# Transformer block: causal linear attention and a group-routed mixture of experts

A Trainium2 kernel in raw Bass, and a series of changes to it. Each change is traced through the code, then its result is given.

The kernel carries 16 batches of 512 tokens through layer norm, causal linear attention, an output projection, a second layer norm, a router and nine feed-forward slots. Each engine runs its own list of entries: `FIRST`, then `STEP` repeated for t = 3 to 15 with a batch lag per entry, then `LAST`. PE fills six PSUM banks and counts `filled`; ACT and DVE empty them and count the `drained` semaphore of the bank, while Pool, among other work, computes low halves and applies weights, and SP moves data. From batch 2 on, queries and keys for `scores` are split into high and low parts (`q_hi`, `q_lo`, `k_hi`, `k_lo`); the first two batches use `kf` and `q_half` directly. The wait values are computed from the lists, so moving an entry changes the order on an engine and can change the counts that others wait for.

## The inputs

The reference program's inputs, by name, type and shape:

~~~text
L0_attn_x: float32 [16, 512, 256]
L0_attn_Wq: float32 [256, 256]
L0_attn_Wk: float32 [256, 256]
L0_attn_Wv: float32 [256, 256]
L0_attn_Wo: float32 [256, 256]
L0_ffn_gate_w: float32 [8, 256]
L0_ffn_correction_bias: float32 [8]
L0_ffn_Wg: float32 [8, 256, 128]
L0_ffn_Wu: float32 [8, 256, 128]
L0_ffn_Wd: float32 [8, 128, 256]
L0_ffn_Wg_s: float32 [256, 128]
L0_ffn_Wu_s: float32 [256, 128]
L0_ffn_Wd_s: float32 [128, 256]
~~~

## The kernel

This version passes the check below. Parts that the changes do not touch are left out, as marked.

~~~python
import concourse.bass as bass
from concourse import mybir
from contextlib import ExitStack
import numpy as np
B, S, D = 16, 512, 256
H, DH = 16, 16
E, FF = 8, 128
GROUPS, TOP_GROUPS, TOP_K = 4, 2, 4
ROUTE_SCALE = 2.5
LN_EPS, ATT_EPS, ROUTE_EPS = 1e-5, 1e-8, 1e-20
P = 128
SUBS = S // P
RG = P // SUBS
KC = D // P
MH = P // DH
PAIRS = H // 2
PER_G = E // GROUPS
SLOTS = E + 1
HALF = SUBS // 2
ET, HR, CW, SM, XB = 3, 3, 4, 8, 2
BANKS = 6
WARM = 16
BEGIN, END = 3, B
STEP = {
# ... lines 25 to 37 left out
    "POOL": """
        split.2.3 weigh.3.3 weigh.4.3 weigh.5.3 rstd2.0.2 split.5.3 split.4.3 split.3.3 rstd1.0.0 weigh.6.3
        take.2.2 take.3.2 weigh.8.3 weigh.7.3 split.8.3 split.6.3 split.7.3 take.1.0 take.0.0 qk.0.0 k_split.0.0 qk.1.0 k_split.1.0
        split.0.2 weigh.2.2 weigh.1.2 split.1.2
        """,
    "DVE": """
        wo.0.2 wo.1.2 ln2_stats.0.2 mask.7.1 mask.5.1 ln2_apply.0.2 blocks.1.2 mask.6.1 mask.4.1 q_split.1.1 ln1_stats.0.0
        gate.6.3 gate.8.3 up.8.3 up.6.3 gate.7.3 state.1.1 blocks.0.0 up.7.3 mask.11.1 mask.8.1 mask.10.1
        mask.9.1 mask.12.1 mask.15.1 mask.14.1 mask.13.1 router.0.2 spread.0.1 route.0.2 gate.0.2 spread.1.1
        gate.1.2 mult.1.1 mult.0.1 rank0.0.2 rank1.0.2 k.0.0 up.0.2 gate.2.2 cum.0.0 q.0.0 up.2.2 k.1.0 up.1.2
        cum.1.0 blocks.2.0 q.1.0 q_split.0.0 result.0.3 mask.0.0 mask.2.0 at.0.1 mask.3.0 den.0.0 mask.1.0 den.1.0
        state.0.0 gate.4.2 at.1.1 gate.3.2 up.4.2 up.3.2 gate.5.2 up.5.2
        """,
    "SP": """
        load_x.0.0 put.1.2 get.1.2 put.0.0 get.0.0 cw_store.0.2 cw_load.1.2 cw_load.0.2 put.2.0 get.2.0
        cw_load.2.2 cw_load.3.2 store.0.3 cw_load.4.2 cw_load.6.2 cw_load.7.2 cw_load.5.2
        """,
}
FIRST = {
# ... lines 57 to 66 left out
    "ACT": """
        piece.0.0 piece.1.0 turn.1.0 turn.0.0 piece.2.0 v.1.0 piece.3.0 k.0.0 piece.4.0 piece.5.0 q.0.0 k.1.0
        q_split.0.0 q.1.0 mask.1.0 v.0.0 mask.3.0 k_turn.0.0 ln1_apply.0.1 mask.7.0 piece.6.0 turn.0.1
        turn.1.1 mask.5.0 q_split.1.0 k_turn.1.0 wide.0.0 mask.9.0 mask.11.0 mask.13.0 piece.7.0 mask.15.0
        k.0.1 q.0.1 wide.1.0 at.0.0 q_split.0.1 q.1.1 mask.1.1 mask.3.1 at.1.0 k.1.1 mask.5.1 mask.7.1
        q_split.1.1 k_turn.1.1 v.1.1 v.0.1 k_turn.0.1 mask.9.1 mask.11.1 piece.8.0 turn.3.0 turn.2.0 mask.13.1
        ln1_apply.0.2 gate.1.0 wide.0.1 mask.15.1 gate.2.0 turn.0.2 gate.0.0 piece.9.0 wide.1.1 route.0.0
        at.0.1 turn.1.2 k.0.2 q.0.2 split.0.0 q_split.0.2 k_split.0.2 k.1.2 at.1.1 v.1.2 k_turn.0.2 v.0.2 q.1.2 k_split.1.2 split.1.0
        gate.3.0 gate.4.0 split.2.0 k_turn.1.2 wide.0.2 gate.5.0 q_split.1.2
        """,
    "POOL": """
        rstd1.0.0 piece.1.0 piece.2.0 piece.3.0 piece.4.0 piece.5.0 rstd1.0.1 qk.0.0 mask.1.0 mask.3.0
        mask.7.0 mask.5.0 qk.1.0 mask.11.0 mask.13.0 mask.9.0 mask.15.0 piece.6.0 at.0.0 piece.7.0 at.1.0
        mask.1.1 qk.0.1 mask.3.1 mask.5.1 rstd2.0.0 mask.9.1 mask.7.1 rstd1.0.2 qk.1.1 piece.8.0 mask.13.1
        mask.11.1 mask.15.1 split.0.0 piece.9.0 weigh.1.0 qk.0.2 k_split.0.2 split.1.0 at.0.1 qk.1.2 k_split.1.2 weigh.2.0 at.1.1
        """,
    "DVE": """
        ln1_stats.0.0 ln1_apply.0.0 piece.0.0 turn.1.0 turn.0.0 ln1_stats.0.1 k.0.0 q.0.0 k.1.0 cum.0.0 q.1.0
        mask.2.0 mask.0.0 mask.4.0 mask.6.0 den.0.0 turn.1.1 turn.0.1 state.0.0 cum.1.0 mask.10.0 mask.8.0
        den.1.0 mask.14.0 spread.0.0 mask.12.0 k.0.1 mult.0.0 q.0.1 state.1.0 spread.1.0 mult.1.0 mask.2.1
        q.1.1 mask.0.1 cum.0.1 wo.0.0 k.1.1 wo.1.0 mask.4.1 ln2_stats.0.0 ln1_stats.0.2 state.0.1
        ln2_apply.0.0 mask.6.1 mask.8.1 mask.10.1 turn.3.0 turn.2.0 state.1.1 cum.1.1 mask.14.1 mask.12.1
        den.0.1 den.1.1 gate.1.0 spread.0.1 turn.0.2 router.0.0 mult.0.1 gate.2.0 gate.0.0 turn.1.2 route.0.0
        rank0.0.0 up.0.0 spread.1.1 rank1.0.0 q.0.2 k.0.2 q_split.0.2 mult.1.1 cum.0.2 up.1.0 k.1.2 cum.1.2 q.1.2 mask.2.2
        mask.3.2 up.2.0 mask.0.2 mask.1.2 den.0.2 gate.4.0 gate.3.0 den.1.2 state.0.2 gate.5.0 up.5.0 up.3.0
        up.4.0
        """,
    "SP": """
        load_x.0.0 consts.0.0 piece.0.0 piece.1.0 piece.2.0 load_x.0.1 piece.3.0 piece.4.0 piece.5.0 piece.6.0
        piece.7.0 load_x.0.2 piece.8.0 piece.9.0 cw_store.0.0 cw_load.3.0 cw_load.0.0 cw_load.2.0 cw_load.1.0
        cw_load.5.0 cw_load.4.0 cw_load.7.0 cw_load.6.0
        """,
}
LAST = {
# ... lines 101 to 122 left out
        weigh.2.14 rstd2.0.15 split.1.14 split.2.14 weigh.3.14 split.3.14 weigh.4.14 weigh.5.14 split.4.14
        split.5.14 take.2.15 weigh.6.14 take.3.15 split.6.14 weigh.8.14 weigh.7.14 split.7.14 split.8.14
        weigh.0.15 weigh.1.15 split.0.15 weigh.2.15 split.1.15 weigh.3.15 split.2.15 split.3.15 weigh.4.15
        weigh.5.15 split.4.15 split.5.15 split.6.15
        """,
    "DVE": """
        wo.0.14 wo.1.14 ln2_stats.0.14 mask.7.15 mask.4.15 mask.5.15 q_split.1.15 ln2_apply.0.14 gate.6.13 blocks.1.14
        mask.6.15 up.6.13 state.1.15 gate.8.13 up.8.13 gate.7.13 up.7.13 mask.8.15 mask.9.15 mask.11.15
        mask.10.15 mask.12.15 mask.13.15 mask.15.15 spread.1.15 router.0.14 spread.0.15 gate.0.14 mask.14.15
        route.0.14 rank0.0.14 rank1.0.14 up.0.14 result.0.13 mult.1.15 mult.0.15 gate.2.14 at.1.15 gate.1.14
        gate.3.14 at.0.15 up.1.14 up.2.14 wo.1.15 wo.0.15 ln2_stats.0.15 up.3.14 ln2_apply.0.15 blocks.1.15
        gate.4.14 gate.5.14 up.4.14 up.5.14 gate.6.14 up.6.14 gate.8.14 gate.7.14 up.8.14 up.7.14 router.0.15
        route.0.15 rank0.0.15 rank1.0.15 gate.1.15 gate.2.15 gate.0.15 up.0.15 up.2.15 up.1.15 result.0.14
# ... lines 136 to 145 left out
BANK = {
# ... lines 147 to 155 left out
BANKED = ("turn", "v", "k", "q", "k_turn", "state", "scores", "o", "wo", "router", "gate", "up")
def entries(text):
    return [(name, int(i), int(n)) for name, i, n in (entry.split(".") for entry in text.split())]
def program(engine):
    step = entries(STEP[engine])
    middle = [(name, i, t - lag) for t in range(BEGIN, END) for name, i, lag in step if 0 <= t - lag < B]
    return entries(FIRST[engine]) + middle + entries(LAST[engine])
def slot_weights(i, b):
    return (i + 1) % SLOTS if b == B - 1 else i
def fills(name, i):
    if name == "scores":
        return [("scores", 4 * i + g) for g in range(4)]
    if name == "values":
        return [("o", i // 2)] if i % 2 == 0 else []
    return [(name, i)] if name in BANKED else []
def nth(engine, names, per=1):
    count, table = 0, {}
    for name, i, b in program(engine):
        if name in names:
            count += per
            table[name, i, b] = count
    return table
def nth_of(engine, name, i, per=1):
    batches = [b for other, j, b in program(engine) if (other, j) == (name, i)]
    return {b: per * (n + 1) for n, b in enumerate(batches)}
def fill_counts():
    count, table = 0, {}
    for name, i, b in program("PE"):
        if name == "scores":
            for g in range(4):
                count += 1
                table["scores", 4 * i + g, b] = count
        elif name in BANKED or name in ("values", "inter"):
            count += 1
            table[name, i, b] = count
    return table
def bank_uses():
    count, table = [0] * BANKS, {}
    for name, i, b in program("PE"):
        for use in fills(name, i):
            count[BANK[use]] += 1
            table[use + (b,)] = count[BANK[use]]
    return table
FILLED, USES = fill_counts(), bank_uses()
TURNED = [{b for name, j, b in program("PE") if (name, j) == part} for part in (("turn", 0), ("turn", 2), ("k_turn", 0))]
def linear_attention_moe(nc, x, w_qkvo, w_gate_up, w_down, w_router, bias, consts, out):
    f32, f32r = mybir.dt.float32, mybir.dt.float32r
    ALU, ACT, AX = mybir.AluOpType, mybir.ActivationFunctionType, mybir.AxisListType
    ctx = ExitStack()
    with ctx:
        def sb(name, shape, dt=f32):
            return ctx.enter_context(nc.sbuf_tensor(name, shape, dt))
        def ps(name, shape):
            return ctx.enter_context(nc.psum_tensor(name, shape, f32))
        def sem(name):
            return ctx.enter_context(nc.semaphore(name))
# ... lines 212 to 251 left out
        def compared(n):
            return compare[:, 0:SUBS * n, 0:2 * n].rearrange("p (s a) (t b) -> p s a t b", s=SUBS, t=2)
# ... lines 254 to 268 left out
        cw_dram = nc.dram_tensor("cw_dram", [2, E, S], f32, kind="Internal").ap()
        x_dram = [nc.dram_tensor(f"x{i}_dram", [2, SUBS * D, P], f32, kind="Internal").ap() for i in (1, 2)]
        k_dram = nc.dram_tensor("k_dram", [2, KC * (SUBS - 1) * P, P], f32, kind="Internal").ap()
# ... lines 272 to 286 left out
        DOWN = nth("PE", ("down",))
# ... lines 288 to 298 left out
        EXPO = nth("ACT", ("k", "q"))
# ... lines 300 to 303 left out
        UNSPLIT = min(b for _, _, b in K_HI)
# ... lines 305 to 326 left out
        GOT = [nth_of("SP", "get", i, 16) for i in range(3)]
# ... lines 328 to 330 left out
        def wait_for(eng, s, value):
            if value > shown.get((id(eng), id(s)), 0):
                eng.wait_ge(s, value)
                shown[id(eng), id(s)] = value
        def wait(eng, s, table, name, i, b):
            if b >= 0:
                wait_for(eng, s, table[name, i, b])
        def wait_filled(eng, name, i, b):
            wait(eng, filled, FILLED, name, i, b)
        def wait_drained(eng, name, i, b):
            if b >= 0:
                wait_for(eng, drained[BANK[name, i]], USES[name, i, b])
        def wait_free(eng, use, b):
            n = USES[use + (b,)] - 1
            if n > 0:
                wait_for(eng, drained[BANK[use]], n)
        def wait_blocks(eng, i, b):
            n = BLOCKED["blocks", i, b] - 1
            if n > 0:
                wait_for(eng, put_done, 64 * n)
            else:
                for j in range(4):
                    wait_filled(eng, "scores", j, UNSPLIT - 1)
        def wait_weighed(eng, i, b):
            if ("weigh", i, b) in WEIGHED:
                wait_for(eng, weighed, WEIGHED["weigh", i, b])
            else:
                wait_for(eng, weighed_dve, WEIGHED_DVE["weigh", i, b])
        def wait_h_lo(eng, i, b):
            if ("split", i, b) in H_LO:
                wait_for(eng, h_lo_done, H_LO["split", i, b])
            else:
                wait_for(eng, h_lo_dve, H_LO_DVE["split", i, b])
        def cw_extra(k):
            return scores[:, k - CW, :, :].rearrange("p a q -> p (a q)")
        def cw_buffer(eng, i, b):
            k = slot_weights(i, b) - 1
            if b == B - 1 and k >= CW:
                wait_for(eng, cw_last[k - CW], 16)
                return cw_extra(k)
            n = E * b + k
            wait_for(eng, cw_loaded[n % CW], 16 * (n // CW + 1))
            return cw_all[:, n % CW, :]
        def wait_at(eng, i, b):
            if b < 0:
                return
            if ("at", i, b) in AT_LO:
                wait_for(eng, at_lo_done, AT_LO["at", i, b])
            else:
                wait_for(eng, at_lo_pool, AT_POOL["at", i, b])
        def wait_normal(eng, which, b):
            for i in (2 * which, 2 * which + 1):
                if b in TURNED[which]:
                    wait_drained(eng, "turn", i, b)
                else:
                    wait_for(eng, taken_lo, TAKEN_LO["take", i, b])
        def slot(b, e, n):
            return divmod(SLOTS * b + e - n, SLOTS)
        GU = 2 * KC * FF
# ... lines 390 to 392 left out
        PIECES = [(w_qkvo[:, kc], 4 * D, wa_hi[:, kc], wa_lo[:, kc]) for kc in range(KC)]
# ... lines 394 to 403 left out
        NP, NS = len(PIECES), len(staging)
        staged = [sem(f"staged{n}") for n in range(NP)]
        GATE_PIECE = [KC + i // 2 for i in range(SLOTS)]
        DOWN_PIECE = [KC + (SLOTS + 1) // 2 + i // 4 for i in range(SLOTS)]
        def wait_split(eng, n):
            if ("piece", n, 0) in SPLIT_DVE:
                wait_for(eng, attn_split, SPLIT_DVE["piece", n, 0])
            else:
                wait_for(eng, split_lo, SPLIT_POOL["piece", n, 0])
# ... lines 413 to 415 left out
            def load_x(b):
                wait_drained(sp, "wo", 0, b - XB)
                wait_drained(sp, "wo", 1, b - XB)
                if b == 0:
                    sp.dma_start(x_in[0][:, 0:HALF, :], x_v[0][:, 0:HALF, :]).then_inc(x_half, 16)
                    sp.dma_start(x_in[0][:, HALF:SUBS, :], x_v[0][:, HALF:SUBS, :]).then_inc(x_loaded[0], 16)
                else:
                    sp.dma_start(x_in[b % XB][:, :, :], x_v[b]).then_inc(x_loaded[b % XB], 16)
# ... lines 424 to 480 left out
        def _(act):
            def weights_high(n):
                _, cols, hi, _ = PIECES[n]
                act.wait_ge(staged[n], 16)
                nc.scalar.activation(hi, staging[n % NS][:, 0:cols], ACT.Copy).then_inc(split_hi, 1)
            act.wait_ge(zeros_set, 1)
            nc.scalar.activation(warm[:, :], power, ACT.Tanh)
            for name, i, b in program("ACT"):
# ... lines 489 to 511 left out
                elif name == "take":
# ... lines 513 to 522 left out
                    nc.scalar.activation(dst[:, i % 2, :].rearrange("p (s n) -> p s n", n=P),
                                         landed[i // 2][:, :, i % 2, :], ACT.Copy).then_inc(taken_hi, 1)
                elif name == "v":
                    if b == 0:
                        act.wait_ge(zeros_set, 2)
                    act.wait_ge(filled, FILLED["v", i, b])
                    for j in range(4):
                        wait_filled(act, "values", j, b - 1)
                    for j in range(2):
                        wait_filled(act, "state", j, b - 1)
                    nc.scalar.activation(v_win[:, 2 * i:2 * i + 2, :, 0:3:2, :]
                                         .rearrange("p s g t d -> p (s g) t d"),
                                         bank[BANK["v", i]][:, :].rearrange("p (g t d) -> p g t d", t=2, d=DH),
                                         ACT.Copy).then_inc(drained[BANK["v", i]], 1)
                elif name in ("k", "q"):
                    e = int(name == "q")
                    act.wait_ge(filled, FILLED[name, i, b])
                    wait_drained(act, name, 1 - i, b if i == 1 else b - 1)
                    nc.scalar.activation(expo[:, e, :], bank[BANK[name, i]][:, :], ACT.Relu, scale=-1.0)\
# ... lines 542 to 545 left out
                elif name == "q_split":
                    act.wait_ge(drained[BANK["q", i]], USES["q", i, b])
                    if b == 0:
                        act.wait_ge(small_in, 48)
                    wait_filled(act, "scores", 11 - 8 * i, b if i == 1 else b - 1)
                    wait_filled(act, "scores", 15 - 8 * i, b if i == 1 else b - 1)
                    dst = q_hi[:, :, :] if ("k_split", i, b) in K_HI else q_half
                    for j in range(2):
                        nc.scalar.activation(dst[:, j, :], qf[:, i, :], ACT.Copy,
                                             scale=cst[:, C_EO + j:C_EO + j + 1]).then_inc(q_half_done, 1)
                elif name == "k_split":
                    act.wait_ge(drained[BANK["k", i]], USES["k", i, b])
                    wait_filled(act, "scores", 8 * i + 3, b - 1)
                    wait_filled(act, "scores", 8 * i + 7, b - 1)
                    nc.scalar.activation(k_hi[:, i, :], kf[:, i, :], ACT.Copy).then_inc(k_hi_done, 1)
                elif name == "k_turn":
                    act.wait_ge(filled, FILLED["k_turn", i, b])
                    wait_filled(act, "state", i, b - 1)
                    nc.scalar.activation(k_tok[:, i, :, :].rearrange("p c d -> p (c d)"),
                                         bank[BANK["k_turn", i]][:, 0:(SUBS - 1) * P], ACT.Copy)\
                        .then_inc(drained[BANK["k_turn", i]], 1)
                elif name == "mask":
                    if b == 0:
                        wait_split(act, KC + 3)
                    act.wait_ge(filled, FILLED["scores", i, b])
                    wait_filled(act, "values", (i // 4 - 2) % 4, b if i >= 8 else b - 1)
                    nc.scalar.activation(scores[:, i % SM, :, :].rearrange("p h q -> p (h q)"),
                                         bank[BANK["scores", i]][:, :], ACT.Copy)\
                        .then_inc(drained[BANK["scores", i]], 1)
                elif name == "wide":
                    act.wait_ge(rden_done, RDEN["den", i, b])
                    nc.scalar.activation(cum[:, i, :].rearrange("p (a d) -> p a d", d=DH),
                                         rden[:, i, :].unsqueeze(2).broadcast_to([P, S // DH, DH]),
                                         ACT.Copy).then_inc(rden_wide, 1)
                elif name == "at":
                    act.wait_ge(drained[BANK["o", i]], USES["o", i, b])
                    wait_filled(act, "wo", 0, b - 1)
                    wait_filled(act, "wo", 1, b - 1)
                    nc.scalar.activation(at_hi[:, i, :], num_t[:, i, :], ACT.Copy).then_inc(at_hi_done, 1)
                elif name == "route":
                    act.wait_ge(drained[BANK["router", 0]], USES["router", 0, b])
                    wait(act, cw_ready, CW_READY, "rank1", 0, b - 1)
                    nc.scalar.activation(sig[:, :, :], logit[:, :, 0:E], ACT.Exp, scale=-1.0)\
                        .then_inc(expn_done, 1)
                elif name == "gate":
                    act.wait_ge(filled, FILLED["gate", i, b])
                    before, e = slot(b, i, ET)
                    if before >= 0:
# ... lines 594 to 596 left out
                elif name == "split":
                    if slot_weights(i, b) == 0:
                        act.wait_ge(drained[BANK["up", i]], USES["up", i, b])
                    else:
                        wait_weighed(act, i, b)
                    before, e = slot(b, i, HR)
                    wait(act, down_done, DOWN, "down", e, before)
                    nc.scalar.activation(h_hi[:, i % HR, :], et[:, i % ET, :], ACT.Copy).then_inc(h_hi_done, 1)
        @block.gpsimd
        def _(pool):
            nc.gpsimd.memset(power, -0.5).then_inc(zeros_set, 1)
            nc.gpsimd.memset(v_win[:, :, :, 1, :], 0.0).then_inc(zeros_set, 1)
            nc.gpsimd.memset(cw[:, :, :], 0.0).then_inc(zeros_set, 1)
            pool.wait_ge(zeros_set, 1)
            for name, i, b in program("POOL"):
                if name == "piece":
                    pool.wait_ge(split_hi, i + 1)
                    _, cols, hi, lo = PIECES[i]
                    nc.gpsimd.tensor_tensor(lo, staging[i % NS][:, 0:cols], hi.bitcast(f32), ALU.subtract)\
                        .then_inc(split_lo, 1)
                elif name == "rstd1":
                    pool.wait_ge(var1_ready, VAR1["ln1_stats", 0, b])
                    wait(pool, norm1_ready, NORM1, "ln1_apply", 0, b - 1)
                    nc.gpsimd.tensor_tensor(rstd1[:, :], veps1[:, :], power, ALU.pow).then_inc(rstd1_ready, 1)
                    pool.wait_ge(rstd1_ready, b + 1)
                    nc.gpsimd.tensor_tensor(shift1[:, :], minus_mean[:, :], rstd1[:, :], ALU.mult)\
                        .then_inc(shift_ready, 1)
                elif name == "take":
                    pool.wait_ge(taken_hi, TAKEN_HI["take", i, b])
                    dst, hi = (xa_lo, xa_hi) if i < 2 else (xt_lo[b % 2], xt_hi[b % 2])
                    nc.gpsimd.tensor_tensor(dst[:, i % 2, :].rearrange("p (s n) -> p s n", n=P),
                                            landed[i // 2][:, :, i % 2, :],
                                            hi[:, i % 2, :].bitcast(f32).rearrange("p (s n) -> p s n", n=P),
                                            ALU.subtract).then_inc(taken_lo, 1)
                elif name == "k_split":
                    pool.wait_ge(k_hi_done, K_HI["k_split", i, b])
                    nc.gpsimd.tensor_tensor(k_lo[:, i, :], kf[:, i, :], k_hi[:, i, :].bitcast(f32), ALU.subtract)\
                        .then_inc(k_lo_done, 1)
                elif name == "rstd2":
                    pool.wait_ge(var2_ready, VAR2["ln2_stats", 0, b])
                    wait(pool, norm2_ready, NORM2, "ln2_apply", 0, b - 1)
                    nc.gpsimd.tensor_tensor(rstd2[:, :], veps2[:, :], power, ALU.pow).then_inc(rstd2_ready, 1)
                elif name == "qk":
                    pool.wait_ge(cum_done, CUM["cum", i, b])
                    pool.wait_ge(drained[BANK["q", i]], USES["q", i, b])
                    nc.gpsimd.tensor_tensor(cum[:, i, :], cum[:, i, :], qf[:, i, :], ALU.mult).then_inc(qk_done, 1)
                elif name == "mask":
                    pool.wait_ge(drained[BANK["scores", i]], USES["scores", i, b])
                    nc.gpsimd.tensor_tensor(scores[:, i % SM, :, :], scores[:, i % SM, :, :],
                                            causal.unsqueeze(1).broadcast_to([P, 4, P]), ALU.mult).then_inc(masked, 1)
                elif name == "at":
                    pool.wait_ge(at_hi_done, AT_HI["at", i, b])
                    nc.gpsimd.tensor_tensor(at_lo[:, i, :], num_t[:, i, :], at_hi[:, i, :].bitcast(f32), ALU.subtract)\
                        .then_inc(at_lo_pool, 1)
                elif name == "weigh":
                    weights = cw_buffer(pool, i, b)
                    pool.wait_ge(drained[BANK["up", i]], USES["up", i, b])
                    nc.gpsimd.tensor_tensor(et[:, i % ET, :], et[:, i % ET, :], weights, ALU.mult).then_inc(weighed, 1)
                elif name == "split":
                    pool.wait_ge(h_hi_done, H_HI["split", i, b])
                    nc.gpsimd.tensor_tensor(h_lo[:, i % HR, :], et[:, i % ET, :], h_hi[:, i % HR, :].bitcast(f32),
                                            ALU.subtract).then_inc(h_lo_done, 1)
        @block.vector
        def _(dve):
            pair = sig_c[:, :, :].rearrange("p s (g t) -> p s g t", t=PER_G)
            own = [0]
            def link(ins):
                own[0] += 1
                ins.then_inc(chain, 1)
                dve.wait_ge(chain, own[0])
            def layernorm_stats(src, mv, veps, ready, loaded=None, value=0):
                for s in range(SUBS):
                    if loaded is not None and s == HALF:
                        dve.wait_ge(loaded, value)
                    last = nc.vector.bn_stats(stats[:, s, :], src[:, s, :])
                link(last)
                for j in range(SUBS):
                    last = nc.vector.bn_aggr(mv[:, j, :], stats[:, j, :])
                link(last)
                nc.vector.tensor_scalar(veps[:, :], mv[:, :, 1], LN_EPS, None, ALU.add).then_inc(ready, 1)
            def beaten(values, n, cmp, before, rank):
                other = values.unsqueeze(2).broadcast_to([P, SUBS, n, n])
                own_v = values.unsqueeze(3).broadcast_to([P, SUBS, n, n])
                nc.vector.tensor_tensor(cmp[:, :, :, 0, :], other, own_v, ALU.is_gt)
                link(nc.vector.tensor_tensor(cmp[:, :, :, 1, :], other, own_v, ALU.is_equal))
                link(nc.vector.tensor_tensor(cmp[:, :, :, 1, :], cmp[:, :, :, 1, :],
                                             before.unsqueeze(1).broadcast_to([P, SUBS, n, n]), ALU.mult))
                link(nc.vector.tensor_reduce(rank[:, :, :], cmp[:, :, :, :, :].rearrange("p s a t b -> p (s a) (t b)"),
                                             AX.X, ALU.add))
            link(nc.vector.memset(compare[:, :, DH:DH + 1], ATT_EPS))
            for name, i, b in program("DVE"):
# ... lines 688 to 715 left out
                elif name in ("k", "q"):
                    dve.wait_ge(exp_done, EXPO[name, i, b])
                    if name == "k":
                        if b - 1 in TURNED[2]:
                            wait_filled(dve, "k_turn", i, b - 1)
                        else:
                            wait(dve, blocked, BLOCKED, "blocks", 2, b - 1)
                        wait_filled(dve, "scores", 8 * i + 3, b - 1)
                        wait_filled(dve, "scores", 8 * i + 7, b - 1)
                        wait(dve, cum_done, CUM, "cum", i, b - 1)
                        if ("k_split", i, b - 1) in K_LO:
                            dve.wait_ge(k_lo_done, K_LO["k_split", i, b - 1])
                    else:
                        wait(dve, q_half_done, Q_HALF, "q_split", i, b - 1)
                        wait_filled(dve, "inter", 2 * i, b - 1)
                        wait_filled(dve, "inter", 2 * i + 1, b - 1)
                        wait(dve, qk_done, QK, "qk", i, b - 1)
                    dst = kf if name == "k" else qf
                    nc.vector.scalar_tensor_tensor(dst[:, i, :], bank[BANK[name, i]][:, :], 0.0,
                                                   expo[:, int(name == "q"), :], ALU.max, ALU.add)\
                        .then_inc(drained[BANK[name, i]], 1)
                elif name == "q_split":
                    dve.wait_ge(q_half_done, Q_HALF["q_split", i, b])
                    for j in range(2):
                        last = nc.vector.scalar_tensor_tensor(q_lo[:, j, :], qf[:, i, :], cst[:, C_EO + j:C_EO + j + 1],
                                                              q_hi[:, j, :].bitcast(f32), ALU.mult, ALU.subtract)
                    last.then_inc(q_lo_done, 1)
                elif name == "blocks":
                    wait_blocks(dve, i, b)
                    if i == 0:
                        dve.wait_ge(norm1_ready, NORM1["ln1_apply", 0, b])
                        src = expo
                    elif i == 1:
                        dve.wait_ge(norm2_ready, NORM2["ln2_apply", 0, b])
                        src = num_t
                    else:
                        dve.wait_ge(drained[BANK["k", 0]], USES["k", 0, b])
                        dve.wait_ge(drained[BANK["k", 1]], USES["k", 1, b])
                        src = kf
                    n = (SUBS - 1) * P if i == 2 else S
# ... lines 756 to 758 left out
                elif name == "state":
                    dve.wait_ge(filled, FILLED["state", i, b])
                    wait_filled(dve, "inter", 2 * i, b - 1)
                    wait_filled(dve, "inter", 2 * i + 1, b - 1)
                    nc.vector.tensor_tensor(st[:, i, :, :],
# ... lines 764 to 766 left out
                        .then_inc(drained[BANK["state", i]], 1)
                    dve.wait_ge(drained[BANK["state", i]], USES["state", i, b])
                    nc.vector.tensor_tensor(st[:, i, 1, :], st[:, i, 0, :], st[:, i, 1, :], ALU.add)\
                        .then_inc(state_done, 1)
# ... lines 771 to 773 left out
                elif name == "cum":
                    dve.wait_ge(drained[BANK["k", i]], USES["k", i, b])
                    wait(dve, rden_spread, SPREAD, "spread", i, b - 1)
                    nc.vector.tensor_tensor_scan(cum[:, i, :], one.broadcast_to([P, S]), kf[:, i, :], 0.0,
                                                 ALU.mult, ALU.add).then_inc(cum_done, 1)
                elif name == "mask":
                    if b == 0:
                        wait_split(dve, KC + 3)
                    dve.wait_ge(filled, FILLED["scores", i, b])
                    wait_filled(dve, "values", (i // 4 - 2) % 4, b if i >= 8 else b - 1)
                    nc.vector.tensor_tensor(scores[:, i % SM, :, :],
# ... lines 785 to 904 left out
        def _(pe):
            def product(dst, lhs, rhs, first, last, shared=False):
                (lh, ll), (rh, rl) = lhs, rhs
                for n, (l, r) in enumerate(((lh, rh), (lh, rl), (ll, rh))):
                    ins = nc.tensor.matmul(dst, l, r, start=first and n == 0, stop=last and n == 2,
                                           skip_group_check=shared)
                return ins
            def cols(parts, *index):
                return tuple(p[index] for p in parts)
            WA, WG, WD = (wa_hi, wa_lo), (wg_hi, wg_lo), (wd_hi, wd_lo)
            XA, AT = (xa_hi, xa_lo), (at_hi, at_lo)
            ALL = slice(None)
# ... lines 917 to 919 left out
            for name, i, b in program("PE"):
                XT = (xt_hi[b % 2], xt_lo[b % 2])
# ... lines 922 to 949 left out
                elif name == "turn":
# ... lines 951 to 955 left out
                    for s in range(SUBS):
                        last = nc.tensor.transpose(bk[:, s * P:(s + 1) * P],
                                                   norm[:, s, (i % 2) * P:(i % 2 + 1) * P], ident)
                    last.then_inc(filled, 1)
                elif name in ("v", "wo"):
                    if name == "v":
# ... lines 962 to 970 left out
                    for j in range(2):
                        s = 2 * i + j
                        for kc in range(KC):
                            last = product(bk[:, j * D:(j + 1) * D], cols(src, ALL, kc, slice(s * P, (s + 1) * P)),
                                           cols(WA, ALL, kc, slice(w0, w0 + D)), kc == 0, kc == KC - 1)
                    last.then_inc(filled, 1)
                elif name in ("k", "q"):
                    w0 = (D if name == "k" else 0) + i * P
# ... lines 979 to 982 left out
                    for kc in range(KC):
                        last = product(bk[:, :], cols(WA, ALL, kc, slice(w0, w0 + P)),
                                       cols(XA, ALL, kc, ALL), kc == 0, kc == KC - 1)
                    last.then_inc(filled, 1)
                elif name == "k_turn":
                    pe.wait_ge(drained[BANK["k", i]], USES["k", i, b])
                    for c in range(SUBS - 1):
                        last = nc.tensor.transpose(bk[:, c * P:(c + 1) * P], kf[:, i, c * P:(c + 1) * P], ident)
                    last.then_inc(filled, 1)
                elif name == "state":
                    if b in TURNED[2]:
                        pe.wait_ge(drained[BANK["k_turn", i]], USES["k_turn", i, b])
                    else:
                        pe.wait_ge(got[2], GOT[2][b])
                    pe.wait_ge(drained[BANK["v", 0]], USES["v", 0, b])
                    pe.wait_ge(drained[BANK["v", 1]], USES["v", 1, b])
                    for c in range(SUBS - 1):
                        last = nc.tensor.matmul(bk[:, c * P:(c + 1) * P].rearrange("p (g t d) -> p g t d", t=2, d=DH),
                                                k_tok[:, i, c, :], v_win[:, c, i * 4:(i + 1) * 4, 0:3:2, :],
                                                start=True, stop=True)
                    last.then_inc(filled, 1)
                elif name == "scores":
                    m, c0 = i // 2, 2 * (i % 2)
                    if ("k_split", m, b) in K_LO:
                        pe.wait_ge(k_lo_done, K_LO["k_split", m, b])
                        pe.wait_ge(q_lo_done, Q_LO["q_split", m, b])
                        pairs = ((k_hi, q_hi[:, :, :]), (k_hi, q_lo[:, :, :]), (k_lo, q_hi[:, :, :]))
                    else:
                        pe.wait_ge(drained[BANK["k", m]], USES["k", m, b])
                        pe.wait_ge(q_half_done, Q_HALF["q_split", m, b])
                        pairs = ((kf, q_half),)
                    for j in range(2):
                        cs = slice((c0 + j) * P, (c0 + j + 1) * P)
                        for n, (keys, queries) in enumerate(pairs):
                            for g in range(4):
                                rows = slice(32 * g, 32 * g + 32)
                                last = nc.tensor.matmul(
                                    bank[BANK["scores", 4 * i + g]][:, j * 2 * P:(j + 1) * 2 * P]
                                    .rearrange("p (h q) -> p h q", h=2),
                                    keys[rows, m, cs], queries[rows, :, cs],
                                    start=n == 0, stop=n == len(pairs) - 1)
                                if j == 1 and n == len(pairs) - 1:
                                    last.then_inc(filled, 1)
                elif name == "values":
                    m = i // 2
                    for g in range(4):
                        pe.wait_ge(drained[BANK["scores", 4 * i + g]], USES["scores", 4 * i + g, b])
                        if ("mask", 4 * i + g, b) in MASKED:
                            pe.wait_ge(masked, MASKED["mask", 4 * i + g, b])
                    pe.wait_ge(drained[BANK["v", i % 2]], USES["v", i % 2, b])
                    for c in (2 * (i % 2), 2 * (i % 2) + 1):
                        for h in range(2):
                            for g in range(4):
                                last = nc.tensor.matmul(
# ... lines 1037 to 1039 left out
                                    start=(c == 0 and h == 0), stop=False, skip_group_check=True)
                    last.then_inc(filled, 1)
                elif name == "inter":
                    m = i // 2
                    pe.wait_ge(drained[BANK["q", m]], USES["q", m, b])
                    for c in ((1,), (2, 3))[i % 2]:
                        if c == 1:
                            pe.wait_ge(drained[BANK["state", m]], USES["state", m, b])
                        else:
                            pe.wait_ge(state_done, 2 * STATE["state", m, b] - 3 + c)
                        last = nc.tensor.matmul(bank[BANK["o", m]][:, c * P:(c + 1) * P], st[:, m, c - 1, :],
                                                qf[:, m, c * P:(c + 1) * P], start=False, stop=True,
                                                skip_group_check=True)
                    last.then_inc(filled, 1)
                elif name == "router":
                    wait_normal(pe, 1, b)
                    whole = [t.bitcast(f32) for t in (XT[0][:, :, :], XT[1][:, :, :])] if b in TURNED[1] else [None]
                    for n, src in enumerate(whole):
                        for kc in range(KC):
                            for s in range(SUBS):
                                rhs = landed[1][:, s, kc, :] if src is None else src[:, kc, s * P:(s + 1) * P]
                                last = nc.tensor.matmul(bk[RG * s:RG * s + RG, 0:P], wr[:, kc, :], rhs,
                                                        start=(n == 0 and kc == 0),
                                                        stop=(n == len(whole) - 1 and kc == KC - 1),
                                                        skip_group_check=True)
                    last.then_inc(filled, 1)
C_IDENT = 0
C_CAUSAL = C_IDENT + P
C_BLOCK = C_CAUSAL + P
C_EO = C_BLOCK + P
C_TIE_E = C_EO + 2
C_TIE_G = C_TIE_E + E * E
C_ONE = C_TIE_G + GROUPS * GROUPS
CONST_COLS = C_ONE + 1
def constants():
    c = np.zeros((P, CONST_COLS), np.float32)
    p = np.arange(P)
    c[:, C_IDENT:C_IDENT + P] = np.eye(P)
    c[:, C_CAUSAL:C_CAUSAL + P] = p[None, :] >= p[:, None]
    c[:, C_BLOCK:C_BLOCK + P] = (p[:, None] // DH) == (p[None, :] // DH)
    c[:, C_EO] = (p // DH) % 2 == 0
    c[:, C_EO + 1] = (p // DH) % 2 == 1
    for at, n in ((C_TIE_E, E), (C_TIE_G, GROUPS)):
        c[:, at:at + n * n] = (np.arange(n)[None, :] < np.arange(n)[:, None]).reshape(-1)
    c[:, C_ONE] = 1.0
    return c
def kernel(**inputs):
# ... lines 1087 to 1097 left out
        "w_gate_up": gu.reshape(P, SLOTS * 2 * KC * FF),
        "w_down": down.transpose(1, 0, 2).reshape(P, SLOTS * D),
        "w_router": np.pad(g["ffn_gate_w"], ((0, RG - E), (0, 0))).T.reshape(KC, P, RG).transpose(1, 0, 2),
        "bias": g["ffn_correction_bias"],
        "consts": constants(),
    }
    nc = bacc.Bacc("TRN2", target_bir_lowering=False, num_devices=1, dynamic_dma_scratch_size=2048)
    ins, args = {}, []
    for name, v in arrays.items():
        v = np.ascontiguousarray(v)
        ins[f"in_{name}"] = v
        args.append(nc.dram_tensor(f"in_{name}", v.shape, mybir.dt.from_np(v.dtype), kind="ExternalInput").ap())
    args.append(nc.dram_tensor("out_y", (B, S, D), mybir.dt.float32, kind="ExternalOutput").ap())
# ... lines 1111 to 1114 left out
~~~

## The check

Each version is built for the chip and then run in the instruction-level simulator with its race detector on. The run must end, and the outputs must be finite and agree with the reference within bounds. A version can fail by a data race (a PSUM bank conflict among them), a semaphore race, a deadlock, NaN or inf, wrong values, a read of memory that it has not written, or a refusal by the build. The simulator fills memory that was never written with NaN and refuses most reads of bytes that still belong to an earlier tile.

## Change 1, to the kernel above

~~~diff
--- before.py
+++ after.py
@@ -1047,9 +1047,11 @@
                             pe.wait_ge(drained[BANK["state", m]], USES["state", m, b])
                         else:
                             pe.wait_ge(state_done, 2 * STATE["state", m, b] - 3 + c)
-                        last = nc.tensor.matmul(bank[BANK["o", m]][:, c * P:(c + 1) * P], st[:, m, c - 1, :],
-                                                qf[:, m, c * P:(c + 1) * P], start=False, stop=True,
-                                                skip_group_check=True)
+                        for g in range(4):
+                            rows = slice(32 * g, 32 * g + 32)
+                            last = nc.tensor.matmul(bank[BANK["o", m]][rows, c * P:(c + 1) * P], st[:, m, c - 1, rows],
+                                                    qf[:, m, c * P:(c + 1) * P], start=False, stop=True,
+                                                    skip_group_check=True)
                     last.then_inc(filled, 1)
                 elif name == "router":
                     wait_normal(pe, 1, b)
@@ -1101,7 +1103,7 @@
         "bias": g["ffn_correction_bias"],
         "consts": constants(),
     }
-    nc = bacc.Bacc("TRN2", target_bir_lowering=False, num_devices=1, dynamic_dma_scratch_size=2048)
+    nc = bacc.Bacc("TRN2", target_bir_lowering=False, num_devices=1, dynamic_dma_scratch_size=512)
     ins, args = {}, []
     for name, v in arrays.items():
         v = np.ascontiguousarray(v)
~~~

The change splits each `inter` matmul into four that each write 32 partitions of the `o` bank from 32 columns of `st`, and lowers `dynamic_dma_scratch_size` from 2048 to 512. Two things are to be checked: whether the four matmuls accumulate the same product over all partitions before `filled` is incremented, and whether a scratch of 512 suffices for every DMA the kernel issues.

A matmul computes `lhsT.T @ rhs`, so column j of `st[:, m, c - 1, :]` becomes partition j of the `o` bank. `rows` runs over 0–31, 32–63, 64–95 and 96–127, which covers all 128 partitions once. The partition slices of `st` and `qf` stay whole, so each output still sums 128 products. `start=False` stays, and written-bits go by 32-partition quadrant and column; each narrow matmul meets the bits the wide one met in its quadrant. `last` is now g = 3 of the final c, and the Trainium skill ("TensorE: Matmul & The Clock Gate") states that matmuls complete in program order. One increment per `inter` entry remains, as `fill_counts` expects, and it covers all four.

The transfers are entries of the SP lists, as in `load_x` with `sp.dma_start`. The Trainium skill ("DMA: Bandwidth & Descriptors") has descriptor rings in SBUF only for GpSimd-issued DMAs; SP's descriptors go straight to the engines. The `@block.gpsimd` body consists of memsets, waits and `tensor_tensor`. A scratch of 512 therefore suffices.

Verdict: it passes the check.

Result: the version passed the check.

## Change 2, to the kernel above

~~~diff
--- before.py
+++ after.py
@@ -41,11 +41,11 @@
         split.0.2 weigh.2.2 weigh.1.2 split.1.2
         """,
     "DVE": """
-        wo.0.2 wo.1.2 ln2_stats.0.2 mask.7.1 mask.5.1 ln2_apply.0.2 blocks.1.2 mask.6.1 mask.4.1 q_split.1.1 ln1_stats.0.0
+        wo.0.2 wo.1.2 ln2_stats.0.2 mask.7.1 mask.5.1 ln2_apply.0.2 blocks.1.2 mask.6.1 mask.4.1 ln1_stats.0.0
         gate.6.3 gate.8.3 up.8.3 up.6.3 gate.7.3 state.1.1 blocks.0.0 up.7.3 mask.11.1 mask.8.1 mask.10.1
         mask.9.1 mask.12.1 mask.15.1 mask.14.1 mask.13.1 router.0.2 spread.0.1 route.0.2 gate.0.2 spread.1.1
         gate.1.2 mult.1.1 mult.0.1 rank0.0.2 rank1.0.2 k.0.0 up.0.2 gate.2.2 cum.0.0 q.0.0 up.2.2 k.1.0 up.1.2
-        cum.1.0 blocks.2.0 q.1.0 q_split.0.0 result.0.3 mask.0.0 mask.2.0 at.0.1 mask.3.0 den.0.0 mask.1.0 den.1.0
+        cum.1.0 blocks.2.0 q.1.0 q_split.0.0 result.0.3 mask.0.0 mask.2.0 at.0.1 mask.3.0 den.0.0 mask.1.0 den.1.0 q_split.1.0
         state.0.0 gate.4.2 at.1.1 gate.3.2 up.4.2 up.3.2 gate.5.2 up.5.2
         """,
     "SP": """
@@ -71,7 +71,7 @@
         k.0.1 q.0.1 wide.1.0 at.0.0 q_split.0.1 q.1.1 mask.1.1 mask.3.1 at.1.0 k.1.1 mask.5.1 mask.7.1
         q_split.1.1 k_turn.1.1 v.1.1 v.0.1 k_turn.0.1 mask.9.1 mask.11.1 piece.8.0 turn.3.0 turn.2.0 mask.13.1
         ln1_apply.0.2 gate.1.0 wide.0.1 mask.15.1 gate.2.0 turn.0.2 gate.0.0 piece.9.0 wide.1.1 route.0.0
-        at.0.1 turn.1.2 k.0.2 q.0.2 split.0.0 q_split.0.2 k_split.0.2 k.1.2 at.1.1 v.1.2 k_turn.0.2 v.0.2 q.1.2 k_split.1.2 split.1.0
+        at.0.1 turn.1.2 k.0.2 k_split.0.2 q.0.2 split.0.0 q_split.0.2 k.1.2 at.1.1 v.1.2 k_turn.0.2 v.0.2 q.1.2 k_split.1.2 split.1.0
         gate.3.0 gate.4.0 split.2.0 k_turn.1.2 wide.0.2 gate.5.0 q_split.1.2
         """,
     "POOL": """
@@ -87,8 +87,8 @@
         q.1.1 mask.0.1 cum.0.1 wo.0.0 k.1.1 wo.1.0 mask.4.1 ln2_stats.0.0 ln1_stats.0.2 state.0.1
         ln2_apply.0.0 mask.6.1 mask.8.1 mask.10.1 turn.3.0 turn.2.0 state.1.1 cum.1.1 mask.14.1 mask.12.1
         den.0.1 den.1.1 gate.1.0 spread.0.1 turn.0.2 router.0.0 mult.0.1 gate.2.0 gate.0.0 turn.1.2 route.0.0
-        rank0.0.0 up.0.0 spread.1.1 rank1.0.0 q.0.2 k.0.2 q_split.0.2 mult.1.1 cum.0.2 up.1.0 k.1.2 cum.1.2 q.1.2 mask.2.2
-        mask.3.2 up.2.0 mask.0.2 mask.1.2 den.0.2 gate.4.0 gate.3.0 den.1.2 state.0.2 gate.5.0 up.5.0 up.3.0
+        rank0.0.0 up.0.0 spread.1.1 rank1.0.0 q.0.2 q_split.0.2 k.0.2 mult.1.1 cum.0.2 up.1.0 k.1.2 cum.1.2 q.1.2 mask.2.2
+        mask.3.2 up.2.0 mask.0.2 mask.1.2 den.0.2 gate.4.0 gate.3.0 den.1.2 q_split.1.2 state.0.2 gate.5.0 up.5.0 up.3.0
         up.4.0
         """,
     "SP": """
@@ -126,7 +126,7 @@
         weigh.5.15 split.4.15 split.5.15 split.6.15
         """,
     "DVE": """
-        wo.0.14 wo.1.14 ln2_stats.0.14 mask.7.15 mask.4.15 mask.5.15 q_split.1.15 ln2_apply.0.14 gate.6.13 blocks.1.14
+        wo.0.14 wo.1.14 ln2_stats.0.14 mask.7.15 mask.4.15 mask.5.15 ln2_apply.0.14 gate.6.13 blocks.1.14
         mask.6.15 up.6.13 state.1.15 gate.8.13 up.8.13 gate.7.13 up.7.13 mask.8.15 mask.9.15 mask.11.15
         mask.10.15 mask.12.15 mask.13.15 mask.15.15 spread.1.15 router.0.14 spread.0.15 gate.0.14 mask.14.15
         route.0.14 rank0.0.14 rank1.0.14 up.0.14 result.0.13 mult.1.15 mult.0.15 gate.2.14 at.1.15 gate.1.14
~~~

The change moves `q_split.1` on DVE behind `den.1` of its own batch, and in `FIRST` puts `q_split.0.2` before `k.0.2` on DVE and `k_split.0.2` before `q.0.2` on ACT. Two things are to be checked: whether every batch gets exactly one `q_split.1` on DVE, and whether the ACT and DVE orders in `FIRST` let every wait on `drained`, `exp_done` and `q_half_done` be met.

`STEP` runs for t = 3 to 15. With lag 0, `q_split.1.0` yields batches 3 to 15; `FIRST` adds `q_split.1.2`, and `LAST` loses `q_split.1.15`. Batches 0 and 1 have no `k_split` entry and use `q_half`. Each of batches 2 to 15 thus gets exactly one DVE `q_split.1`.

In `FIRST`, ACT now runs `k.0.2 k_split.0.2 q.0.2`. `k_split.0.2` executes `act.wait_ge(drained[BANK["k", i]], USES["k", i, b])`, and that drain is the `.then_inc(drained[BANK[name, i]], 1)` of DVE's `k.0.2`. DVE now runs `q.0.2 q_split.0.2 k.0.2`. Its `q.0.2` waits for `exp_done` at `EXPO`: `q.0.2` is the tenth `k` or `q` entry on ACT, so it needs 10, while ACT has given 9, ending with `k.0.2`.

ACT's tenth lies behind `k_split.0.2`; that waits for DVE's `k.0.2`; that lies behind DVE's `q.0.2`, which waits for the tenth. The Trainium skill ("PSUM — Partial Sum Buffer") gives both engines strict FIFO queues, so neither steps past its wait. The later `q_split.1.2` is never reached.

Verdict: it deadlocks.

Result: the version deadlocked.

~~~text
DeadlockException: Deadlock detected!
simulate(): machine quiescent with 35 timeline(s) still parked — deadlock:
  core 0 I-1104: parked on SemWait { wait: SyncWait { sync_type: semaphore, id: 124, ant_name: Some("drained4"), wait_mode: sem_ge_imm, wait_value: Some(13), wait_reg: None }, receive_overhead_ns: 8 }
  core 0 I-1106: parked on DeviceAcquire { device: Engine { engine: Activation, component: WAIT_STAGE }, role: OTHER, parts: DeviceParts { mask: 65535, mode: 0 } }
  core 0 I-1108: parked on DeviceAcquire { device: Engine { engine: Activation, component: WAIT_STAGE }, role: OTHER, parts: DeviceParts { mask: 65535, mode: 0 } }
  core 0 I-1110: parked on DeviceAcquire { device: Engine { engine: Activation, component: WAIT_STAGE }, role: OTHER, parts: DeviceParts { mask: 65535, mode: 0 } }
[cut]
~~~

## Change 3, to the kernel above

~~~diff
--- before.py
+++ after.py
@@ -723,8 +723,6 @@
                         wait_filled(dve, "scores", 8 * i + 3, b - 1)
                         wait_filled(dve, "scores", 8 * i + 7, b - 1)
                         wait(dve, cum_done, CUM, "cum", i, b - 1)
-                        if ("k_split", i, b - 1) in K_LO:
-                            dve.wait_ge(k_lo_done, K_LO["k_split", i, b - 1])
                     else:
                         wait(dve, q_half_done, Q_HALF, "q_split", i, b - 1)
                         wait_filled(dve, "inter", 2 * i, b - 1)
@@ -734,12 +732,6 @@
                     nc.vector.scalar_tensor_tensor(dst[:, i, :], bank[BANK[name, i]][:, :], 0.0,
                                                    expo[:, int(name == "q"), :], ALU.max, ALU.add)\
                         .then_inc(drained[BANK[name, i]], 1)
-                elif name == "q_split":
-                    dve.wait_ge(q_half_done, Q_HALF["q_split", i, b])
-                    for j in range(2):
-                        last = nc.vector.scalar_tensor_tensor(q_lo[:, j, :], qf[:, i, :], cst[:, C_EO + j:C_EO + j + 1],
-                                                              q_hi[:, j, :].bitcast(f32), ALU.mult, ALU.subtract)
-                    last.then_inc(q_lo_done, 1)
                 elif name == "blocks":
                     wait_blocks(dve, i, b)
                     if i == 0:
@@ -1003,26 +995,18 @@
                     last.then_inc(filled, 1)
                 elif name == "scores":
                     m, c0 = i // 2, 2 * (i % 2)
-                    if ("k_split", m, b) in K_LO:
-                        pe.wait_ge(k_lo_done, K_LO["k_split", m, b])
-                        pe.wait_ge(q_lo_done, Q_LO["q_split", m, b])
-                        pairs = ((k_hi, q_hi[:, :, :]), (k_hi, q_lo[:, :, :]), (k_lo, q_hi[:, :, :]))
-                    else:
-                        pe.wait_ge(drained[BANK["k", m]], USES["k", m, b])
-                        pe.wait_ge(q_half_done, Q_HALF["q_split", m, b])
-                        pairs = ((kf, q_half),)
+                    pe.wait_ge(drained[BANK["k", m]], USES["k", m, b])
+                    pe.wait_ge(q_half_done, Q_HALF["q_split", m, b])
                     for j in range(2):
                         cs = slice((c0 + j) * P, (c0 + j + 1) * P)
-                        for n, (keys, queries) in enumerate(pairs):
-                            for g in range(4):
-                                rows = slice(32 * g, 32 * g + 32)
-                                last = nc.tensor.matmul(
-                                    bank[BANK["scores", 4 * i + g]][:, j * 2 * P:(j + 1) * 2 * P]
-                                    .rearrange("p (h q) -> p h q", h=2),
-                                    keys[rows, m, cs], queries[rows, :, cs],
-                                    start=n == 0, stop=n == len(pairs) - 1)
-                                if j == 1 and n == len(pairs) - 1:
-                                    last.then_inc(filled, 1)
+                        for g in range(4):
+                            rows = slice(32 * g, 32 * g + 32)
+                            last = nc.tensor.matmul(
+                                bank[BANK["scores", 4 * i + g]][:, j * 2 * P:(j + 1) * 2 * P]
+                                .rearrange("p (h q) -> p h q", h=2),
+                                kf[rows, m, cs], q_half[rows, :, cs], start=True, stop=True)
+                            if j == 1:
+                                last.then_inc(filled, 1)
                 elif name == "values":
                     m = i // 2
                     for g in range(4):
~~~

The change makes `scores` multiply `kf` by `q_half` in every batch, and removes the DVE `q_split` body and the DVE wait on `k_lo_done`. Two things are to be checked: whether DVE `k` overwrites `kf` only after Pool's `k_split` has read it, and whether `q_half` holds the current batch's full-precision masked queries in every batch in which `scores` reads it.

DVE `k` of batch b writes `kf[:, i, :]`, which Pool's `k_split` of batch b - 1 reads. Two waits on `k_lo_done` put the read first: DVE's own, and PE's in `scores`, which DVE inherits through `filled`. The diff deletes both, so `k.0` of batch 3 loses them. That entry, however, stands behind `blocks.0.0` in the DVE list.

ACT keeps `dst = q_hi[:, :, :] if ("k_split", i, b) in K_HI else q_half`, and `k_split` starts at batch 2. From there `q_half` gets no new queries, yet `scores` reads it. Its bytes are also reused: `wait_blocks` holds the first `blocks` write for `scores` of `UNSPLIT - 1`, batch 1, the last batch meant to read `q_half`.

At t = 3 `blocks.1.2` is that first write and `blocks.0.0` the second, so n = 1: it waits for `put_done` at 64, then `norm1_ready`. PE reads `q_half` for scores 8–11 of batch 2 once `q_half_done` reaches 12. DVE's waits for those fills, `mask.11.1 mask.8.1 mask.10.1` and `mask.9.1`, come later. The write races with the reads, before the stale values can be compared.

Verdict: it fails with a data race.

Result: the version failed with a data race.

~~~text
RaceCondition: Single-core race (core 0)
WRITE(blocks) without proper synchronization with prior op READ(blocks) which is PE instruction #716, but this WRITE is only synchronized with PE instructions through #703.
Prior Instruction I-8800 :  PE Matmult wait:S[q_half_done]>=12 out=[dt.float32@bank4_set:[[512, 128], [1, 256]]] in=[dt.float32@blocks_set:[[1024, 32], [512, 2], [1, 128]], dt.float32@kf_set+512:[[1024, 32], [1, 128]]] start_tensor_calc=True stop_tensor_calc=True tile_size=(32, 128) tile_position=(0, 0) 
Current Instruction I-4278 : DVE StreamTranspose wait:S[norm1_ready]>=4 out=[dt.float32@blocks_set:[[1024, 128], [1, 512]]] in=[dt.float32@expo_set:[[1024, 128], [1, 512]]] 
~~~
